# A change to a kernel

A Trainium2 kernel in raw Bass. Each change is traced through the code before it is run; then its result is given, and at the end why.

## The inputs

From the reference program:

~~~python
kernel_name = 'mk_xattn_ffn_d4_seqx_r4_c5ddf2'
~~~

The reference program's inputs, by name, type and shape:

~~~text
x: float32 [8, 256, 256]
ctx_768: float32 [8, 256, 192]
L0_xattn_Wv: float32 [128, 256]
L0_xattn_bv: float32 [128]
L0_xattn_Wt: float32 [128, 192]
L0_xattn_bt: float32 [128]
L0_ffn_shared_up: float32 [2, 128, 256]
L0_ffn_shared_down: float32 [2, 256, 128]
L0_ffn_routed_up: float32 [16, 128, 256]
L0_ffn_routed_down: float32 [16, 256, 128]
L0_ffn_router_w: float32 [16, 256]
L1_xattn_Wq: float32 [256, 1024]
L1_xattn_Wk: float32 [192, 1024]
L1_xattn_Wv: float32 [192, 1024]
L1_xattn_Wo: float32 [1024, 256]
L1_xattn_bo: float32 [256]
L1_ffn_w_gate: float32 [1024, 256]
L1_ffn_w_up: float32 [1024, 256]
L1_ffn_w_down: float32 [256, 1024]
L2_xattn_Wq: float32 [256, 512]
L2_xattn_Wk: float32 [192, 512]
L2_xattn_Wv: float32 [192, 512]
L2_xattn_Wo: float32 [512, 256]
L2_xattn_bo: float32 [256]
L2_ffn_Wv: float32 [256, 256]
L2_ffn_bv: float32 [256]
L2_ffn_Wg: float32 [8, 256]
L2_ffn_bg: float32 [8]
L2_ffn_Wp: float32 [8, 8, 256]
L2_ffn_alpha: float32 []
L2_ffn_g_r: float32 [8]
L2_ffn_b_r: float32 [8]
L2_ffn_g_c: float32 [8]
L2_ffn_b_c: float32 [8]
L2_ffn_W1: float32 [8, 32, 256]
L2_ffn_b1: float32 [8, 32]
L2_ffn_W2: float32 [8, 256, 32]
L2_ffn_b2: float32 [8, 256]
L3_xattn_W_d2v: float32 [256, 192]
L3_xattn_b_d2v: float32 [256]
L3_xattn_W_img: float32 [256, 256]
L3_xattn_b_img: float32 [256]
L3_xattn_W_txt: float32 [256, 256]
L3_xattn_b_txt: float32 [256]
L3_xattn_W_att0: float32 [128, 256]
L3_xattn_b_att0: float32 [128]
L3_xattn_W_att1: float32 [128, 256]
L3_xattn_b_att1: float32 [128]
L3_xattn_W_f1: float32 [1024, 512]
L3_xattn_b_f1: float32 [1024]
L3_xattn_W_f2: float32 [256, 1024]
L3_xattn_b_f2: float32 [256]
L3_ffn_Wr: float32 [256, 8]
L3_ffn_br: float32 [8]
L3_ffn_W1: float32 [8, 256, 1024]
L3_ffn_b1: float32 [8, 1024]
L3_ffn_W2: float32 [8, 1024, 256]
L3_ffn_b2: float32 [8, 256]
~~~

## The kernel

This version passes the check below. Parts that the changes do not touch are left out, as marked.

~~~python
import concourse.bass as bass
from concourse import mybir
from concourse.alu_op_type import AluOpType as ALU
from contextlib import ExitStack
F32 = mybir.dt.float32
BF16 = mybir.dt.bfloat16
ACT = mybir.ActivationFunctionType
AX = mybir.AxisListType.X
ds = bass.ds
P = 128
D = 256
KD = D // P
DC = 192
B, S = 8, 256
T = B * S
# ... lines 16 to 19 left out
HALF_C = DC - P
# ... lines 21 to 26 left out
class Order:
    def __init__(self, sem):
        self.sem, self.n, self.loop = sem, 0, None
# ... lines 30 to 35 left out
    def mark(self, ins):
        self.n += 1
        return ins.then_inc(self.sem, 1)
    def wait(self, eng):
        eng.wait_ge(self.sem, self.n if self.loop is None else self.loop[0] * self.loop[1] + self.n)
# ... lines 41 to 43 left out
def stage(emit):
    def scoped(K):
# ... lines 46 to 49 left out
        outer, K.sem = K.sem, take
        emit(K)
        K.sem = outer
# ... lines 53 to 55 left out
def load_rows(eng, dst, src, sem):
    rows = src.shape[0]
    full = rows // P
    eng.dma_start(dst[:, 0:full, :], src[0:full * P, :].rearrange("(k p) n -> p k n", p=P)).then_inc(sem, 16)
    if rows % P:
        eng.dma_start(dst[0:rows % P, full, :], src[full * P:rows, :]).then_inc(sem, 16)
        return 32
    return 16
def start(K):
    nc, a = K.nc, K.a
    loaded, id0 = K.sem("start_loaded"), K.sem("start_ident")
    with nc.Block() as block:
        @block.sync
        def _(sp):
# ... lines 70 to 75 stand in the diff
            pool.memset(K.ones[:], 1.0)
            pool.memset(K.round[:], ROUND)
            pool.wait_ge(id0, 1)
            pool.affine_select(out=K.ident[:], in_=K.ident[:], compare_op=ALU.not_equal, fill=1.0, base=0,
                               pattern=[[-1, P]], channel_multiplier=1).then_inc(id0, 1)
            pool.wait_ge(id0, 2)
            pool.tensor_copy(K.identb[:], K.ident[:])
def finish(K):
    stored = K.sem("stored")
    with K.nc.Block() as block:
        @block.sync
        def _(sp):
            sp.dma_start(K.a["out"].rearrange("b (h p) d -> p (b h) d", p=P), K.X[:]).then_inc(stored, 16)
            sp.wait_ge(stored, 16)
def layernorm(K, name, load=None, quant=None):
    nc, X, XT = K.nc, K.X, K.XT
    with ExitStack() as ctx:
        def sb(n, shape, dt=F32):
            return ctx.enter_context(nc.sbuf_tensor(f"{name}_{n}", shape, dt))
        G = TPC
# ... lines 96 to 106 left out
        stats, std_ok, coef_ok = K.sem(name + "_stats"), K.sem(name + "_std"), K.sem(name + "_coef")
        xn_ready, t_done, t_read = K.sem(name + "_xn"), K.sem(name + "_tdone"), K.sem(name + "_tread")
        q_ready = K.sem(name + "_q") if quant else None
        with nc.Block() as block:
            if load:
                @block.sync
                def _(sp):
                    load(sp)
            @block.vector
            def _(dve):
                o = K.dve_order
                with dve.Fori(0, NT // G) as g:
                    for j in range(G):
                        dve.bn_stats(st[:, ds(g * G + j, 1), :], X[:, ds(g * G + j, 1), :]).then_inc(stats, 1)
# ... lines 121 to 131 left out
                with dve.Fori(0, NT // G) as g:
                    if quant:
# ... lines 134 to 137 left out
                        o.mark(dve.tensor_copy(inv127[:, ds(g * G, G)], amax[:]))
# ... lines 139 to 145 left out
                    else:
                        for k in range(KD):
                            dve.wait_ge(t_done, KD * g + k + 1)
                            dve.tensor_copy(XT[:, k, ds(g * CH, CH)], K.bank[k][:]).then_inc(t_read, 1)
            @block.scalar
            def _(act):
                act.wait_ge(coef_ok, 1)
                act.activation(std, var, ACT.Sqrt).then_inc(std_ok, 1)
                act.wait_ge(coef_ok, 2)
                with act.Fori(0, NT // G) as g:
                    act.wait_ge(q_ready, g) if quant else act.wait_ge(t_done, KD * g)
                    for j in range(G):
                        act.activation(xn[:, j, :], X[:, ds(g * G + j, 1), :], ACT.Identity,
                                       bias=nmr[:, ds(g * G + j, 1)], scale=rstd[:, ds(g * G + j, 1)]).then_inc(xn_ready, 1)
                    if quant:
                        for k in range(KD):
                            act.wait_ge(t_done, KD * g + k + 1)
                            act.activation(XQT[:, k, ds(g * CH, CH)], K.bank[k][:, 0:CH // 2].bitcast(BF16), ACT.Copy).then_inc(t_read, 1)
            @block.tensor
            def _(pe):
                src, ident = (xq, K.identb) if quant else (xn, K.ident)
                with pe.Fori(0, NT // G) as g:
                    if quant:
                        pe.wait_ge(q_ready, g + 1)
                    else:
                        pe.wait_ge(xn_ready, G * (g + 1))
                    pe.wait_ge(t_read, KD * g)
                    for k in range(KD):
                        out = K.bank[k][:, 0:CH // 2].bitcast(BF16) if quant else K.bank[k][:]
                        for j in range(G):
                            last = pe.transpose(out[:, j * P:(j + 1) * P], src[:, j, k * P:(k + 1) * P], ident[:])
                        last.then_inc(t_done, 1)
@stage
def l0_cosine(K):
    nc, a, X, XT, CT, bank = K.nc, K.a, K.X, K.XT, K.CT, K.bank
    HV = 128
    with ExitStack() as ctx:
        def sb(n, shape, dt=F32):
            return ctx.enter_context(nc.sbuf_tensor("l0x_" + n, shape, dt))
        wv, wt, bv, bt = sb("wv", [P, KD, HV]), sb("wt", [P, 2, HV]), sb("bv", [P, 1]), sb("bt", [P, 1])
        vT, tT, sq = sb("vT", [P, CH]), sb("tT", [P, CH]), sb("sq", [P, 2, CH])
        norm, rn, lim, cos = sb("norm", [P, 2 * TPC]), sb("rn", [P, 2 * TPC]), sb("lim", [P, TPC, S]), sb("cos", [P, TPC, S])
        loaded = K.sem("l0x_loaded")
        def load(sp):
            load_rows(sp, wv, a["L0_xattn_WvT"], loaded)
# ... lines 191 to 195 left out
        proj, sides, norms, roots, recips, dots, added = (
            K.sem("l0x_" + n) for n in ("proj", "sides", "norms", "roots", "recips", "dots", "added"))
        with nc.Block() as block:
            @block.tensor
            def _(pe):
                with pe.Fori(0, NC) as c:
                    pe.wait_ge(sides, 4 * c)
                    for k in range(KD):
                        pe.matmul(bank[0][:], wv[:, k, :], XT[:, k, ds(c * CH, CH)], start=k == 0, stop=k == 1)
                    pe.matmul(bank[1][:], wt[:, 0, :], CT[:, 0, ds(c * CH, CH)], start=True, stop=False)
                    pe.matmul(bank[1][:], wt[0:HALF_C, 1, :], CT[0:HALF_C, 1, ds(c * CH, CH)], start=False,
# ... lines 207 to 218 left out
                    for j in range(TPC):
                        b, i = j // 2, j % 2
                        last = pe.matmul(bank[4 + b][:, i * S:(i + 1) * S], vT[:, j * P:(j + 1) * P],
                                         tT[:, b * S:(b + 1) * S], start=True, stop=True)
                    last.then_inc(dots, 1)
            @block.scalar
            def _(act):
                with act.Fori(0, NC) as c:
                    act.wait_ge(proj, c + 1)
                    act.wait_ge(dots, c)
                    act.activation(sq[:, 0, :], bank[0][:], ACT.Square, bias=bv[:]).then_inc(sides, 1)
                    act.activation(sq[:, 1, :], bank[1][:], ACT.Square, bias=bt[:]).then_inc(sides, 1)
                    act.activation(vT[:], bank[0][:], ACT.Identity, bias=bv[:]).then_inc(sides, 1)
                    act.activation(tT[:], bank[1][:], ACT.Identity, bias=bt[:]).then_inc(sides, 1)
                    act.wait_ge(norms, c + 1)
                    act.activation(norm[:], bank[2][:, 0:2 * TPC], ACT.Sqrt).then_inc(roots, 1)
            @block.vector
            def _(dve):
                o = K.dve_order
                with dve.Fori(0, NC) as c:
# ... lines 239 to 242 left out
                    for j in range(TPC):
                        b = j // 2
                        o.mark(dve.tensor_scalar(lim[:, j, :], bank[3][:, b * S:(b + 1) * S], rn[:, j:j + 1],
                                                 1.0 / COS_EPS, ALU.mult, ALU.min))
                    o.wait(dve)
                    for j in range(TPC):
                        b, i = j // 2, j % 2
                        o.mark(dve.tensor_tensor(cos[:, j, :], bank[4 + b][:, i * S:(i + 1) * S], lim[:, j, :], ALU.mult))
                    o.wait(dve)
                    for j in range(TPC):
                        xt = X[:, ds(c * TPC + j, 1), :]
# ... lines 254 to 267 left out
def router(K, name, E, k, w, bias, gates, over_all):
    nc, XT, bank = K.nc, K.XT, K.bank
    with ExitStack() as ctx:
        def sb(n, shape, dt=F32):
            return ctx.enter_context(nc.sbuf_tensor(f"{name}_{n}", shape, dt))
# ... lines 273 to 275 left out
        lg, cp, tr, sh, xp = (K.sem(f"{name}_{n}") for n in ("logits", "copied", "turned", "shifted", "exp"))
        with nc.Block() as block:
            @block.tensor
            def _(pe):
                with pe.Fori(0, NC) as c:
                    pe.wait_ge(cp, c)
                    for kk in range(KD):
                        last = pe.matmul(bank[0][0:E, :], w[:, kk, :], XT[:, kk, ds(c * CH, CH)], start=kk == 0, stop=kk == 1)
                    last.then_inc(lg, 1)
                pe.wait_ge(cp, NC)
                for t in range(NT):
                    last = pe.transpose(bank[1][:, t * E:(t + 1) * E], lT[:, t * P:(t + 1) * P], K.ident[0:E, 0:E])
                last.then_inc(tr, 1)
            @block.scalar
            def _(act):
                with act.Fori(0, NC) as c:
                    act.wait_ge(lg, c + 1)
                    if bias is None:
                        act.activation(lT[:, ds(c * CH, CH)], bank[0][0:E, :], ACT.Copy).then_inc(cp, 1)
                    else:
                        act.activation(lT[:, ds(c * CH, CH)], bank[0][0:E, :], ACT.Identity, bias=bias).then_inc(cp, 1)
                act.wait_ge(sh, 1)
                act.activation(ex[:], ex[:], ACT.Exp).then_inc(xp, 1)
# ... lines 299 to 321 left out
def experts(K, name, E, HT, up, down, b1, func, gates):
    nc, X, XT, bank = K.nc, K.X, K.XT, K.bank
    H = HT * P
# ... lines 325 to 328 left out
    with ExitStack() as ctx:
        def sb(n, shape, dt=F32):
            return ctx.enter_context(nc.sbuf_tensor(f"{name}_{n}", shape, dt))
# ... lines 332 to 334 left out
        up_done, h_done, y_done, added = (K.sem(f"{name}_{n}") for n in ("updone", "hdone", "ydone", "added"))
        loaded = [K.sem(f"{name}_loaded{s}") for s in range(2)]
# ... lines 337 to 343 left out
        with nc.Block() as block:
            @block.sync
            def _(sp):
                def load(e, s):
                    sp.dma_start(wu[s][:], up[ds(e, 1), :, :].rearrange("e (k p) n -> p (e k) n", p=P)).then_inc(loaded[s], 16)
                    sp.dma_start(wd[s][:], down[ds(e, 1), :, :].rearrange("e (k p) n -> p (e k) n", p=P)).then_inc(loaded[s], 16)
                for s in range(2):
                    load(s, s)
                with sp.Fori(0, E // 2 - 1) as pair:
                    for s in range(2):
                        sp.wait_ge(y_done, 2 * NC * (pair * 2 + s + 1) + 2 * (NP - 1))
                        load(pair * 2 + 2 + s, s)
            @block.tensor
            def _(pe):
                pe.sem_inc(y_done, 2 * (NP - 1)) if NP > 1 else None
                with pe.Fori(0, E // 2) as pair:
                    for s in range(2):
                        def chunk(c, par):
                            n = (pair * 2 + s) * NC + c
                            pe.wait_ge(loaded[s], 32 * (pair + 1))
                            for m in range(HT):
                                b = par if small else m % UB
                                pe.wait_ge(h_done, n * HT + m + 1)
                                for k in range(KD):
                                    last = pe.matmul(bank[b][:], wu[s][:, k, m * P:(m + 1) * P], XT[:, k, ds(c * CH, CH)],
# ... lines 369 to 382 left out
            def _(act):
                act.sem_inc(h_done, UB)
                with act.Fori(0, E // 2) as pair:
                    for s in range(2):
                        def chunk(c, par):
                            n = (pair * 2 + s) * NC + c
                            act.wait_ge(y_done, 2 * n)
                            for m in range(HT):
                                b = par if small else m % UB
                                act.wait_ge(up_done, n * HT + m + 1)
                                bias = {} if b1 is None else {"bias": b1(m, pair * 2 + s)}
                                act.activation(h[:, par, m, :], bank[b][:], func, **bias).then_inc(h_done, 1)
                        chunks(act, chunk)
            @block.vector
            def _(dve):
                dve.sem_inc(added, TPC * NP)
                with dve.Fori(0, E // 2) as pair:
                    for s in range(2):
                        def chunk(c, par):
                            n = (pair * 2 + s) * NC + c
                            dve.wait_ge(added, (n + NP) * TPC)
                            for half in range(2):
                                dve.wait_ge(y_done, 2 * (n + NP - 1) + half + 1)
                                for i in range(2):
                                    t = c * TPC + half * 2 + i
                                    xt = X[:, ds(t, 1), :].rearrange("p a d -> p (a d)")
# ... lines 409 to 412 left out
def l0_ffn(K):
    nc, a = K.nc, K.a
    E, NS = 16, 2
    with ExitStack() as ctx:
        w = ctx.enter_context(nc.sbuf_tensor("l0f_wr", [P, KD, E], F32))
        gates = ctx.enter_context(nc.sbuf_tensor("l0f_gates", [P, NT, NS + E], F32))
        loaded = K.sem("l0f_loaded")
# ... lines 420 to 425 left out
            def _(pool):
                pool.memset(gates[:, :, 0:NS], 1.0)
        router(K, "l0r", E, 4, w, None, gates[:, :, NS:NS + E], True)
        experts(K, "l0e", NS + E, 1, a["L0_ffn_upT"], a["L0_ffn_downT"], None, ACT.Gelu,
                lambda t, e: gates[:, ds(t, 1), ds(e, 1)].rearrange("p a e -> p (a e)"))
def cross_attention(K, name, H, wq_d, wk_d, wv_d, wo_d, bo_d):
    nc, a, X, XT, CT, bank = K.nc, K.a, K.X, K.XT, K.CT, K.bank
    DH = 64
    HP, G, QT = H // 2, H // 8, S // P
    Q = HP + 2 * G
    R = 2 * G + 1
    sc, tp, ob, pj = bank[0:2], bank[2:4], bank[4:6], bank[6:8]
    with ExitStack() as ctx:
        def sb(n, shape, dt=F32):
            return ctx.enter_context(nc.sbuf_tensor(f"{name}_{n}", shape, dt))
# ... lines 441 to 447 stand in the diff
        pt = sb("pt", [P, 2, 2 * S])
        sums, rsum = sb("sums", [P, QT, H]), sb("rsum", [P, QT, 8])
        o, oT, tmp = sb("o", [P, QT, H * DH]), sb("oT", [P, QT, HP, P]), sb("tmp", [P, QT, D])
        loaded = K.sem(name + "_loaded")
        def load(sp):
            n = load_rows(sp, wq, wq_d, loaded) + load_rows(sp, wk, wk_d, loaded) + load_rows(sp, wv, wv_d, loaded)
            n += load_rows(sp, wo, wo_d, loaded)
            sp.dma_start(bo[:], bo_d.rearrange("(a n) -> a n", a=1).partition_broadcast(P)).then_inc(loaded, 16)
            sp.wait_ge(loaded, n + 16)
        layernorm(K, name + "_ln", load)
        ctb_ready, pj_done, pj_read = (K.sem(f"{name}_{x}") for x in ("ctb", "pjdone", "pjread"))
        s_done, max_done, exp_done, t_done, pt_ready, pv_done = (
# ... lines 460 to 466 stand in the diff
            vp(0)
            with eng.Fori(0, B - 1) as b:
                if order:
                    order.begin(b, per_trip)
                main(b), qkp(b + 1), drain(b), vp(b + 1), tail(b)
                if order:
                    order.end(B - 1)
            main(B - 1), drain(B - 1), tail(B - 1)
        def nothing(b):
            pass
        with nc.Block() as block:
            @block.gpsimd
# ... lines 479 to 499 stand in the diff
                        n = HP + u
# ... lines 501 to 516 stand in the diff
                    pe.wait_ge(exp_done, 2 * (n + 1) + EC)
                    pe.wait_ge(pt_ready, n)
                    for kt in range(2):
                        for q in range(QT):
                            c = (kt * QT + q) * P
                            last = pe.transpose(tp[h % 2][:, c:c + P], pr[:, h % 2, q, kt * P:(kt + 1) * P], K.ident[:])
                    last.then_inc(t_done, 1)
                def values(b, h):
                    n = b * H + h
                    g = h // 8
                    pe.wait_ge(pt_ready, n + 2)
                    if h == 0:
                        pe.wait_ge(pj_read, (b + 1) * Q + 1)
                    for q in range(QT):
                        if h % 8 == 0:
                            pe.wait_ge(o_read[q], b * R + g)
                        for kt in range(2):
                            c = (kt * QT + q) * P
                            last = pe.matmul(ob[q][:, (h % 8) * DH:(h % 8 + 1) * DH], pt[:, h % 2, c:c + P],
                                             v[:, kt, h * DH:(h + 1) * DH], start=kt == 0, stop=kt == 1)
# ... lines 537 to 544 left out
                def drain(b):
                    turn(b, H - 1)
                    values(b, H - 2)
                    values(b, H - 1)
                def tail(b):
                    for g in range(G):
                        for q in range(QT):
                            pe.wait_ge(o_read[q], b * R + G + g)
                            for i in range(4):
                                last = pe.transpose(ob[q][:, i * P:(i + 1) * P], o[:, q, (g * 4 + i) * P:(g * 4 + i + 1) * P], K.ident[:])
                            last.then_inc(o_ready[q], 1)
                    for q in range(QT):
                        pe.wait_ge(o_read[q], b * R + 2 * G)
# ... lines 558 to 563 stand in the diff
                act.sem_inc(pj_read, 1)
                act.sem_inc(exp_done, EC)
                def copy_qk(b):
# ... lines 567 to 574 stand in the diff
                        n = HP + u
                        act.wait_ge(pj_done, b * Q + n + 1)
                        act.activation(v[:, u % 2, (u // 2) * CH:(u // 2 + 1) * CH], pj[n % 2][:], ACT.Copy).then_inc(pj_read, 1)
                def main(b):
                    for h in range(H):
                        n = b * H + h
                        act.wait_ge(max_done, n + 1)
                        act.wait_ge(t_done, n)
                        if h % 8 == 0:
                            act.wait_ge(rs_done, b * G + h // 8)
                        for q in range(QT):
                            act.activation(pr[:, h % 2, q, :], sc[h % 2][:, q * S:(q + 1) * S], ACT.Exp, bias=nmax[:, h % 2, q:q + 1],
                                           accum_out=sums[:, q, h:h + 1]).then_inc(exp_done, 1)
                schedule(act, copy_qk, copy_v, main, nothing, nothing)
# ... lines 589 to 594 stand in the diff
                if RC:
                    dve.sem_inc(rs_done, RC)
                def maximum(b, h):
                    n = b * H + h
                    dve.wait_ge(s_done, n + 1)
                    dve.wait_ge(exp_done, 2 * n)
                    dve.tensor_reduce(nmax[:, h % 2, :], sc[h % 2][:].rearrange("p (q s) -> p q s", q=QT), AX, ALU.max,
                                      negate=True).then_inc(max_done, 1)
                def copy_turned(b, h):
                    n = b * H + h
                    dve.wait_ge(t_done, n + 2)
                    dve.wait_ge(pv_done, n)
                    dve.tensor_copy(pt[:, h % 2, :], tp[h % 2][:]).then_inc(pt_ready, 1)
                def normalise(b, g):
                    dve.wait_ge(pv_done, b * H + 8 * (g + 1) + 1)
                    dve.wait_ge(o_read[QT - 1], b * R + g)
                    dve.reciprocal(rsum[:], sums[:, :, g * 8:(g + 1) * 8]).then_inc(rs_done, 1)
                    dve.wait_ge(rs_done, b * G + g + 1 + RC)
                    for q in range(QT):
                        dve.tensor_tensor(o[:, q, g * CH:(g + 1) * CH].rearrange("p (h d) -> p h d", d=DH),
                                          ob[q][:].rearrange("p (h d) -> p h d", d=DH),
                                          rsum[:, q, :].unsqueeze(2).to_broadcast([P, 8, DH]), ALU.mult).then_inc(o_read[q], 1)
# ... lines 617 to 626 left out
                def tail(b):
# ... lines 628 to 634 left out
                    for q in range(QT):
                        dve.wait_ge(o_read[q], (b + 1) * R)
                        xt = X[:, ds(b * QT + q, 1), :]
# ... lines 638 to 645 left out
def ternary(K, name, weights, ones_bank=None):
    nc = K.nc
    with ExitStack() as ctx:
# ... lines 649 to 652 left out
        summed, total, ready = K.sem(name + "_summed"), K.sem(name + "_total"), K.sem(name + "_thr")
        loaded = [K.sem(f"{name}_loaded{i}") for i in range(n_w)]
        with nc.Block() as block:
            @block.sync
            def _(sp):
                for i, (w, src, _, _) in enumerate(weights):
                    load_rows(sp, w, src, loaded[i])
            @block.vector
            def _(dve):
# ... lines 662 to 675 left out
                for i, (w, src, _, scale) in enumerate(weights):
                    count = src.shape[0] * src.shape[1]
                    o.mark(dve.tensor_scalar(scale, K.bank[0][:, i:i + 1], 1.0 / count, 1e-5, ALU.mult, ALU.max))
                o.wait(dve)
                for i, (_, _, _, scale) in enumerate(weights):
                    o.mark(dve.tensor_scalar(thr[:, 0, i:i + 1], scale, 0.5, None, ALU.mult))
                    o.mark(dve.tensor_scalar(thr[:, 1, i:i + 1], scale, -0.5, None, ALU.mult))
# ... lines 683 to 693 left out
            def _(pe):
                pe.wait_ge(summed, 1)
                pe.matmul(K.bank[0][:, 0:n_w], K.ones[:], asum[:], start=True, stop=True).then_inc(total, 1)
def row_parts(rows):
    full = rows // P
    parts = [(slice(0, P), slice(0, full))]
    return parts + ([(slice(0, rows % P), slice(full, full + 1))] if rows % P else [])
@stage
def l1_ffn(K):
# ... lines 703 to 705 left out
    with ExitStack() as ctx:
        def sb(n, shape, dt=F32):
            return ctx.enter_context(nc.sbuf_tensor("l1f_" + n, shape, dt))
        qg, qu, qd = sb("qg", [P, KD, N], BF16), sb("qu", [P, KD, N], BF16), sb("qd", [P, KN, D], BF16)
        scale = sb("scale", [P, 3])
        XQ, inv = sb("xq_t", [P, KD, T], BF16), sb("inv", [P, NT])
        with ExitStack() as wctx:
            wg, wu, wd = (wctx.enter_context(nc.sbuf_tensor("l1f_" + n, s, F32)) for n, s in
                          (("wg", [P, KD, N]), ("wu", [P, KD, N]), ("wd", [P, KN, D])))
            ternary(K, "l1t", [(wg, a["L1_ffn_w_gateT"], qg, scale[:, 0:1]), (wu, a["L1_ffn_w_upT"], qu, scale[:, 1:2]),
                               (wd, a["L1_ffn_w_downT"], qd, scale[:, 2:3])])
# ... lines 717 to 721 left out
        gate_done, up_done, gate_ok, h_ok, q_ok, turned, hT_ok, y_done, added, scl_ok = (
            K.sem("l1f_" + n) for n in ("gate", "up", "gateok", "hok", "qok", "turned", "htok", "ydone", "added", "sclok"))
        gb, ub, tb, yb = bank[0:2], bank[2:4], bank[4], bank[5]
        with nc.Block() as block:
            @block.tensor
            def _(pe):
                def products(out, q, t):
                    for half in range(2):
                        for k in range(KD):
                            last = pe.matmul(out[half][:], XQ[:, k, ds(t * P, P)], q[:, k, half * CH:(half + 1) * CH],
# ... lines 732 to 754 left out
            def _(act):
                act.wait_ge(scl_ok, 2)
                with act.Fori(0, NT) as t:
                    act.wait_ge(gate_done, t + 1)
                    act.wait_ge(h_ok, t)
                    act.activation(g[:, 0:CH], gb[0][:], ACT.Silu, scale=sg[:, ds(t, 1)])
                    act.activation(g[:, CH:N], gb[1][:], ACT.Silu, scale=sg[:, ds(t, 1)]).then_inc(gate_ok, 1)
                    act.wait_ge(turned, t + 1)
                    act.wait_ge(y_done, t)
                    act.activation(hT[:].rearrange("p i n -> p (i n)"), tb[:].bitcast(BF16), ACT.Copy).then_inc(hT_ok, 1)
            @block.vector
            def _(dve):
                o = K.dve_order
                dve.tensor_scalar(sg[:], inv[:], scale[:, 0:1], None, ALU.mult).then_inc(scl_ok, 1)
                dve.tensor_scalar(su[:], inv[:], scale[:, 1:2], None, ALU.mult).then_inc(scl_ok, 1)
                dve.wait_ge(scl_ok, 2)
                with dve.Fori(0, NT) as t:
# ... lines 772 to 774 left out
                    for half in range(2):
                        c = slice(half * CH, (half + 1) * CH)
                        ins = dve.scalar_tensor_tensor(h[:, c], ub[half][:], su[:, ds(t, 1)], g[:, c], ALU.mult, ALU.mult)
# ... lines 778 to 781 left out
                    o.mark(dve.tensor_scalar(down[:], hinv[:], scale[:, 2:3], None, ALU.mult))
# ... lines 783 to 787 left out
                    xt = X[:, ds(t, 1), :].rearrange("p a d -> p (a d)")
# ... lines 789 to 791 left out
def l2_ffn(K):
# ... lines 793 to 797 left out
    with ExitStack() as ctx:
        def sb(n, shape, dt=F32):
            return ctx.enter_context(nc.sbuf_tensor("l2f_" + n, shape, dt))
        wv, w1, w2 = sb("wv", [P, KD, D]), sb("w1", [P, KD, N1]), sb("w2", [P, KD, D])
# ... lines 802 to 809 left out
        loaded = K.sem("l2f_loaded")
        def load(sp):
            n = load_rows(sp, wv, a["L2_ffn_WvT"], loaded) + load_rows(sp, w1, a["L2_ffn_W1cat"], loaded)
# ... lines 813 to 821 left out
        v_done, v_ok, s_done, r_ok, css_ok, c_ok, var_ok, std_ok, sh, xp, silu, h_ok, turned, t_ok, y_done, added, al, sg = (
            K.sem("l2f_" + n) for n in names)
        with nc.Block() as block:
            @block.tensor
            def _(pe):
                with pe.Fori(0, NC) as c:
                    pe.wait_ge(t_ok, 3 * c)
                    for m in range(KD):
                        for k in range(KD):
                            last = pe.matmul(bank[m][:], wv[:, k, m * P:(m + 1) * P], XT[:, k, ds(c * CH, CH)], start=k == 0, stop=k == KD - 1)
# ... lines 832 to 846 left out
                    for j in range(TPC):
                        w = slice(j * P, (j + 1) * P)
# ... lines 849 to 856 left out
            def _(act):
                act.wait_ge(al, 1)
                act.activation(alpha[:], alpha[:], ACT.Sigmoid).then_inc(sg, 1)
                with act.Fori(0, NC) as c:
# ... lines 861 to 865 left out
                    act.activation(z[:, 1, :, :].rearrange("p t e -> p (t e)"), css[:], ACT.Sqrt, scale=1.0 / PROJ).then_inc(c_ok, 1)
# ... lines 867 to 872 left out
                    act.activation(weT[:], bank[0][0:E, :], ACT.Copy).then_inc(t_ok, 1)
                    act.activation(hT[:, 0, :], bank[6][:], ACT.Copy).then_inc(t_ok, 1)
            @block.vector
            def _(dve):
# ... lines 877 to 882 left out
                with dve.Fori(0, NC) as c:
# ... lines 884 to 919 left out
                    for j in range(TPC):
                        dve.wait_ge(y_done, TPC * c + TPC)
                        xt = X[:, ds(c * TPC + j, 1), :].rearrange("p a d -> p (a d)")
                        dve.tensor_tensor(xt, xt, bank[2 + j // 2][:, (j % 2) * D:(j % 2 + 1) * D], ALU.add).then_inc(added, 1)
                    o.end(NC)
def global_quant(K, name, items):
# ... lines 926 to 928 left out
    with ExitStack() as ctx:
        def sb(n, shape, dt=F32):
            return ctx.enter_context(nc.sbuf_tensor(f"{name}_{n}", shape, dt))
        part_max, item_max = sb("pmax", [P, n_p]), sb("imax", [P, n_i])
        top, inv = sb("top", [n_i, 1]), sb("inv", [P, n_i])
        maxed, turned, topped, spread, inv_ok, scaled = (K.sem(f"{name}_{x}") for x in ("maxed", "turned", "topped", "spread", "inv", "scaled"))
        with nc.Block() as block:
# ... lines 936 to 964 left out
            def _(pe):
                pe.wait_ge(maxed, n_i)
                pe.transpose(K.bank[0][0:n_i, 0:P], item_max[:], K.ident[:]).then_inc(turned, 1)
                pe.wait_ge(topped, 1)
                pe.matmul(K.bank[1][:, 0:n_i], top[:].to_broadcast([n_i, P]), K.ident[0:n_i, 0:n_i], start=True, stop=True).then_inc(spread, 1)
            @block.scalar
            def _(act):
                act.wait_ge(inv_ok, n_i)
                for i, (parts, _) in enumerate(items):
                    for x, q in parts:
                        p = x.shape[0]
                        act.activation(x, x, ACT.Identity, bias=K.round[0:p, :], scale=inv[0:p, i:i + 1]).then_inc(scaled, 1)
def bit_linear(K, name, jobs, relu=False):
# ... lines 978 to 981 left out
    with ExitStack() as ctx:
        scale = ctx.enter_context(nc.sbuf_tensor(name + "_scale", [P, len(jobs)], F32))
        scale_ok, done, read = K.sem(name + "_scale"), K.sem(name + "_done"), K.sem(name + "_read")
        with nc.Block() as block:
            @block.vector
            def _(dve):
                for j, job in enumerate(jobs):
                    dve.tensor_tensor(scale[:, j:j + 1], job[4], job[5], ALU.mult).then_inc(scale_ok, 1)
            @block.tensor
            def _(pe):
                with pe.Fori(0, NC) as c:
                    for u, (j, m) in enumerate(units):
                        q, qw, rows = jobs[j][:3]
                        pe.wait_ge(read, c * len(units) + u + 1)
                        kts = -(-rows // P)
                        for k in range(kts):
                            p = min(P, rows - k * P)
                            last = pe.matmul(K.bank[u % R][:], qw[0:p, k, m * P:(m + 1) * P], q[0:p, k, ds(c * CH, CH)], start=k == 0, stop=k == kts - 1)
                        last.then_inc(done, 1)
            @block.scalar
            def _(act):
                act.sem_inc(read, R)
                act.wait_ge(scale_ok, len(jobs))
                with act.Fori(0, NC) as c:
                    for u, (j, m) in enumerate(units):
                        out, bias = jobs[j][3], jobs[j][6]
                        act.wait_ge(done, c * len(units) + u + 1)
                        act.activation(out[:, m, ds(c * CH, CH)], K.bank[u % R][:], ACT.Relu if relu else ACT.Identity,
                                       bias=bias[:, m:m + 1], scale=scale[:, j:j + 1]).then_inc(read, 1)
def shared_key_attention(K, name, F, kv):
    nc, bank = K.nc, K.bank
    NB, QT, A = 2, S // P, len(kv)
    with ExitStack() as ctx:
        def sb(n, shape, dt=F32):
            return ctx.enter_context(nc.sbuf_tensor(f"{name}_{n}", shape, dt))
        fs, kb, kt = sb("fs", [P, NB, S]), sb("kb", [P, NB, S]), sb("kt", [P, NB, 2, P])
        nmax, sums, rs = sb("nmax", [P, NB * QT]), sb("sums", [P, NB * QT]), sb("rs", [P, NB * QT])
        pr, pt = sb("pr", [P, NB, QT, S]), sb("pt", [P, NB, 2 * S])
        kb_ok, fs_ok, s_done, kt_ok, max_ok, exp_ok, pr_ok, t_done, pt_ok, y_done, added = (
            K.sem(f"{name}_{x}") for x in ("kb", "fs", "sdone", "kt", "max", "exp", "pr", "tdone", "pt", "ydone", "added"))
        with nc.Block() as block:
            @block.gpsimd
            def _(pool):
                with pool.Fori(0, B // NB) as g:
                    for i in range(A):
                        n = g * A + i
                        pool.wait_ge(t_done, n)
                        pool.tensor_copy(kb[:].rearrange("p b s -> p (b s)"), kv[i][:, ds(g * NB * S, NB * S)]).then_inc(kb_ok, 1)
            @block.tensor
            def _(pe):
                with pe.Fori(0, B // NB) as g:
                    for i in range(A):
# ... lines 1034 to 1036 left out
                        for b in range(NB):
                            for q in range(QT):
                                last = pe.matmul(bank[b][:, q * S:(q + 1) * S], fs[:, b, q * P:(q + 1) * P], kb[:, b, :], start=True, stop=True)
# ... lines 1040 to 1055 left out
                        for b in range(NB):
                            pe.wait_ge(pt_ok, NB * n + b + 1)
                            for k in range(2):
                                last = pe.matmul(bank[5][:, b * S:(b + 1) * S], kt[:, b, k, :], pt[:, b, k * S:(k + 1) * S], start=k == 0, stop=k == 1)
                        last.then_inc(y_done, 1)
            @block.scalar
            def _(act):
                with act.Fori(0, B // NB) as g:
                    for i in range(A):
                        n = g * A + i
                        act.wait_ge(t_done, n)
                        for b in range(NB):
                            act.wait_ge(max_ok, NB * n + b + 1)
                            for q in range(QT):
                                x = b * QT + q
                                act.activation(pr[:, b, q, :], bank[b][:, q * S:(q + 1) * S], ACT.Exp, bias=nmax[:, x:x + 1],
                                               scale=D ** -0.5, accum_out=sums[:, x:x + 1]).then_inc(exp_ok, 1)
                        act.wait_ge(s_done, (NB + NB) * n + NB + 1)
                        act.wait_ge(y_done, n)
                        act.activation(kt[:].rearrange("p b k s -> p (b k s)"), bank[2][:], ACT.Copy).then_inc(kt_ok, 1)
            @block.vector
            def _(dve):
                o = K.dve_order
                with dve.Fori(0, B // NB) as g:
                    o.begin(g, A * NB * 3)
                    for i in range(A):
                        n = g * A + i
                        fb = F[:, :, ds(g * NB * S, NB * S)]
                        dve.wait_ge(added, n)
                        dve.tensor_tensor(fs[:].rearrange("p b s -> p (b s)"), fb[:, 0, :], fb[:, 1, :], ALU.add).then_inc(fs_ok, 1)
                        for b in range(NB):
                            dve.wait_ge(s_done, (NB + NB) * n + b + 1)
                            w = slice(b * QT, (b + 1) * QT)
                            o.step(dve, dve.tensor_reduce(nmax[:, w], bank[b][:].rearrange("p (q s) -> p q s", q=QT), AX, ALU.max, negate=True))
                            dve.tensor_scalar(nmax[:, w], nmax[:, w], D ** -0.5, None, ALU.mult).then_inc(max_ok, 1)
                        for b in range(NB):
                            dve.wait_ge(exp_ok, QT * (NB * n + b + 1))
                            w = slice(b * QT, (b + 1) * QT)
# ... lines 1094 to 1107 left out
                        dve.tensor_tensor(fb, fb, bank[5][:].unsqueeze(1).to_broadcast([P, KD, NB * S]), ALU.add).then_inc(added, 1)
                    o.end(B // NB)
@stage
def l3_xattn(K):
    nc, a, X, XT, CT, bank = K.nc, K.a, K.X, K.XT, K.CT, K.bank
    N = 1024
    KN = N // P
    with ExitStack() as ctx:
        def sb(n, shape, dt=F32, c=ctx):
            return c.enter_context(nc.sbuf_tensor("l3x_" + n, shape, dt))
        ws = [("d2v", DC, D), ("img", D, D), ("txt", D, D), ("att0", D, P), ("att1", D, P), ("f1", 2 * D, N), ("f2", N, D)]
        q, scale, bias = {}, sb("wscale", [P, len(ws)]), {}
# ... lines 1120 to 1122 left out
        wsc = {n: scale[:, i:i + 1] for i, (n, _, _) in enumerate(ws)}
        loaded = K.sem("l3x_loaded")
# ... lines 1125 to 1135 left out
        with ExitStack() as c1:
# ... lines 1137 to 1140 left out
            global_quant(K, "l3q0", [([(CT[:, 0, :], qa[:, 0, :]), (CT[0:HALF_C, 1, :], qa[0:HALF_C, 1, :])], s[:, 0:1]),
                                     ([(XT[:, k, :], qa[:, 2 + k, :]) for k in range(KD)], s[:, 1:2])])
            VIS, FUSED = CT, XT
# ... lines 1144 to 1148 left out
            with nc.Block() as block:
                @block.vector
                def _(dve):
                    for k in range(KD):
                        K.dve_order.step(dve, dve.tensor_reduce(avg[:, k, :], IMG[:, k, :].rearrange("p (b s) -> p b s", s=S), AX, ALU.add))
                    dve.tensor_scalar(avg[:], avg[:], 1.0 / S, None, ALU.mult)
# ... lines 1155 to 1161 left out
            with nc.Block() as block:
                @block.vector
                def _(dve):
                    for k in range(KD):
                        dve.tensor_copy(qa[:, 2 + k, :].rearrange("p (b s) -> p b s", s=S), avg_q[:, k, :].unsqueeze(2).to_broadcast([P, B, S]))
# ... lines 1167 to 1170 left out
        y_done, y_read = K.sem("l3x_ydone"), K.sem("l3x_yread")
        with nc.Block() as block:
            @block.tensor
            def _(pe):
                with pe.Fori(0, NT // 2) as g:
                    for i in range(2):
                        pe.wait_ge(y_read, 2 * g + i + 1)
                        for k in range(KN):
                            last = pe.matmul(bank[i][:, 0:D], qh[:, k, ds((g * 2 + i) * P, P)], q["f2"][:, k, :], start=k == 0, stop=k == KN - 1)
                        last.then_inc(y_done, 1)
            @block.vector
            def _(dve):
                o = K.dve_order
                dve.sem_inc(y_read, 2)
                o.step(dve, dve.tensor_tensor(out_scale[:], s[:, 5:6], wsc["f2"], ALU.mult))
                with dve.Fori(0, NT // 2) as g:
                    o.begin(g, 2)
                    for i in range(2):
                        dve.wait_ge(y_done, 2 * g + i + 1)
                        dve.scalar_tensor_tensor(tmp[:, i, :], bank[i][:, 0:D], out_scale[:], bias["f2"][:], ALU.mult, ALU.add).then_inc(y_read, 1)
                        dve.wait_ge(y_read, 2 * g + i + 3)
                        xt = X[:, ds(g * 2 + i, 1), :]
                        o.mark(dve.tensor_tensor(xt, xt, tmp[:, i:i + 1, :], ALU.add))
                    o.wait(dve)
                    o.end(NT // 2)
        hctx.close()
@stage
def l3_ffn(K):
    nc, a, X, bank = K.nc, K.a, K.X, K.bank
    E, N = 8, 1024
    with ExitStack() as ctx:
        def sb(n, shape, dt=F32):
            return ctx.enter_context(nc.sbuf_tensor("l3f_" + n, shape, dt))
        w, br, b1, b2 = sb("wr", [P, KD, E]), sb("br", [E, 1]), sb("b1", [P, E, N // P]), sb("b2", [E, D])
        gates, gT = sb("gates", [P, NT, E]), sb("gT", [E, T])
        loaded = K.sem("l3f_loaded")
# ... lines 1207 to 1214 left out
        turned, copied, biased = (K.sem("l3f_" + n) for n in ("turned", "copied", "biased"))
        with nc.Block() as block:
# ... lines 1217 to 1232 left out
            def _(act):
                for c in range(NC):
                    act.wait_ge(turned, c + 1)
                    act.activation(gT[:, c * CH:(c + 1) * CH], bank[c][0:E, :], ACT.Copy).then_inc(copied, 1)
            @block.vector
            def _(dve):
                for t in range(NT):
                    dve.wait_ge(biased, t - t % 2 + 2)
                    bk = bank[4 + (t // 2) % 4] if t < 2 * TPC else bank[(t // 2) % 4]
                    dve.tensor_tensor(X[:, t, :], X[:, t, :], bk[:, (t % 2) * D:(t % 2 + 1) * D], ALU.add)
        experts(K, "l3e", E, N // P, a["L3_ffn_W1"], a["L3_ffn_W2"],
                lambda m, e: b1[:, ds(e, 1), m], ACT.Relu, lambda t, e: gates[:, ds(t, 1), ds(e, 1)].rearrange("p a e -> p (a e)"))
def build(nc, a, first=0, last=7):
    with ExitStack() as ctx:
        K = Shared()
        K.nc, K.a = nc, a
        K.sem = lambda n: ctx.enter_context(nc.semaphore(n))
        def sb(n, shape, dt=F32):
            return ctx.enter_context(nc.sbuf_tensor(n, shape, dt))
        K.X, K.XT, K.CT = sb("X", [P, NT, D]), sb("XT", [P, KD, T]), sb("CT", [P, 2, T])
        K.ident, K.identb, K.ones = sb("ident", [P, P]), sb("identb", [P, P], BF16), sb("ones", [P, P])
        K.round, K.carry = sb("round", [P, 1]), sb("carry", [P, 1])
        K.bank = [ctx.enter_context(nc.psum_tensor(f"bank{i}", [P, CH], F32)) for i in range(8)]
        K.dve_order, K.act_order, K.pool_order = (Order(K.sem(n)) for n in ("dve_order", "act_order", "pool_order"))
# ... lines 1257 to 1300 left out
    data = arrays(inputs)
# ... lines 1302 to 1306 left out
~~~

## The check

Each version is built for the chip and then run in the instruction-level simulator with its race detector on. The run must end, and the outputs must be finite and agree with the reference within bounds. A version can fail by a data race, a semaphore race, a deadlock, NaN or inf, wrong values, a read of memory that it has not written, or a refusal by the build. The simulator fills memory that was never written with NaN and refuses most reads of bytes that still belong to an earlier tile. The race detector takes semaphore waits and drains, with what follows from them, as order. Queue order serves between TensorE's matmuls and transposes, except in the row-tile case below; on another engine it does not order a compute instruction's write after an earlier compute instruction's read, whatever the distance. It also counts as data races, when nothing orders them, two engines on one PSUM bank and 32-partition quadrant, reads included; two matmuls from different row tiles of one tiling mode into one bank and quadrant; and two Pool instructions in which different Q7 cores both read or both write the same 16 partitions, the cores being counted from each operand's start partition. A wait on an engine's compute instruction covers its earlier compute instructions. Most reads of SBUF or PSUM bytes last written under another tensor's name are refused, padding included.

## Change 1, to the kernel above

~~~diff
--- before.py
+++ after.py
@@ -70,6 +70,9 @@
             sp.dma_start(K.X[:], a["x"].rearrange("b (h p) d -> p (b h) d", p=P)).then_inc(loaded, 16)
             n = 16 + load_rows(sp, K.CT, a["ctxT"], loaded)
             sp.wait_ge(loaded, n)
+        @block.vector
+        def _(dve):
+            dve.memset(K.CT[HALF_C:P, 1, :], 0.0)
         @block.gpsimd
         def _(pool):
             pool.memset(K.ident[:], 0.0).then_inc(id0, 1)
@@ -441,7 +444,7 @@
         wq, wk, wv = sb("wq", [P, KD, H * DH]), sb("wk", [P, 2, H * DH]), sb("wv", [P, 2, H * DH])
         wo, bo = sb("wo", [P, HP, D]), sb("bo", [P, D])
         ctb = sb("ctb", [P, 2, S])
-        qk = sb("qk", [P, HP, 2 * S])
+        qk = sb("qk", [P, HP, 3 * S])
         v = sb("v", [P, 2, H * DH])
         nmax = sb("nmax", [P, 2, QT])
         pr = sb("pr", [P, 2, QT, S])
@@ -460,7 +463,7 @@
             K.sem(f"{name}_{x}") for x in ("sdone", "maxdone", "expdone", "tdone", "ptready", "pvdone"))
         o_ready = [K.sem(f"{name}_oready{q}") for q in range(QT)]
         o_read = [K.sem(f"{name}_oread{q}") for q in range(QT)]
-        rs_done = K.sem(name + "_rsdone")
+        rs_done, zeroed = K.sem(name + "_rsdone"), K.sem(name + "_zeroed")
         EC, RC = 2, G - 1
         def schedule(eng, qkp, vp, main, drain, tail, order=None, per_trip=0):
             qkp(0)
@@ -479,21 +482,20 @@
             def _(pool):
                 def copy_context(b):
                     pool.wait_ge(pj_done, Q * b)
-                    pool.tensor_copy(ctb[:, 0, :], CT[:, 0, ds(b * S, S)]).then_inc(ctb_ready, 1)
-                    pool.tensor_copy(ctb[0:HALF_C, 1, :], CT[0:HALF_C, 1, ds(b * S, S)]).then_inc(ctb_ready, 1)
+                    pool.tensor_copy(ctb[:], CT[:, :, ds(b * S, S)]).then_inc(ctb_ready, 1)
                 with pool.Fori(0, B) as b:
                     copy_context(b)
             @block.tensor
             def _(pe):
                 def qk_products(b):
-                    pe.wait_ge(ctb_ready, 2 * (b + 1))
+                    pe.wait_ge(ctb_ready, b + 1)
                     for p in range(HP):
                         pe.wait_ge(pj_read, b * Q + p)
                         t, w = pj[p % 2], slice(p * P, (p + 1) * P)
                         for k in range(KD):
                             pe.matmul(t[:, 0:S], wq[:, k, w], XT[:, k, ds(b * S, S)], start=k == 0, stop=k == KD - 1)
                         pe.matmul(t[:, S:2 * S], wk[:, 0, w], ctb[:, 0, :], start=True, stop=False)
-                        pe.matmul(t[:, S:2 * S], wk[0:HALF_C, 1, w], ctb[0:HALF_C, 1, :], start=False, stop=True).then_inc(pj_done, 1)
+                        pe.matmul(t[:, S:2 * S], wk[:, 1, w], ctb[:, 1, :], start=False, stop=True).then_inc(pj_done, 1)
                 def v_products(b):
                     for u in range(2 * G):
                         kt, g = u % 2, u // 2
@@ -501,16 +503,15 @@
                         pe.wait_ge(pj_read, b * Q + n)
                         t, w = pj[n % 2], slice(g * CH, (g + 1) * CH)
                         pe.matmul(t[:], ctb[:, 0, kt * P:(kt + 1) * P], wv[:, 0, w], start=True, stop=False)
-                        pe.matmul(t[:], ctb[0:HALF_C, 1, kt * P:(kt + 1) * P], wv[0:HALF_C, 1, w], start=False,
+                        pe.matmul(t[:], ctb[:, 1, kt * P:(kt + 1) * P], wv[:, 1, w], start=False,
                                   stop=True).then_inc(pj_done, 1)
                 def scores(b, h):
                     n = b * H + h
                     pe.wait_ge(pj_read, b * Q + h // 2 + 2)
                     pe.wait_ge(exp_done, 2 * n)
-                    r = slice((h % 2) * DH, (h % 2 + 1) * DH)
                     for q in range(QT):
-                        last = pe.matmul(sc[h % 2][:, q * S:(q + 1) * S], qk[r, h // 2, q * P:(q + 1) * P],
-                                         qk[r, h // 2, S:2 * S], start=True, stop=True)
+                        last = pe.matmul(sc[h % 2][:, q * S:(q + 1) * S], qk[:, h // 2, (h % 2) * S + q * P:(h % 2) * S + (q + 1) * P],
+                                         qk[:, h // 2, 2 * S:3 * S], start=True, stop=True)
                     last.then_inc(s_done, 1)
                 def turn(b, h):
                     n = b * H + h
@@ -558,6 +559,7 @@
                         for p in range(HP):
                             last = pe.matmul(ob[q][:, 0:D], oT[:, q, p, :], wo[:, p, :], start=p == 0, stop=p == HP - 1)
                         last.then_inc(o_ready[q], 1)
+                pe.wait_ge(zeroed, 4)
                 schedule(pe, qk_products, v_products, main, drain, tail)
             @block.scalar
             def _(act):
@@ -567,8 +569,10 @@
                     act.wait_ge(s_done, H * b)
                     for p in range(HP):
                         act.wait_ge(pj_done, b * Q + p + 1)
-                        act.activation(qk[:, p, 0:S], pj[p % 2][:, 0:S], ACT.Copy, scale=DH ** -0.5)
-                        act.activation(qk[:, p, S:2 * S], pj[p % 2][:, S:2 * S], ACT.Copy).then_inc(pj_read, 1)
+                        for i in range(2):
+                            r = slice(i * DH, (i + 1) * DH)
+                            act.activation(qk[r, p, i * S:(i + 1) * S], pj[p % 2][r, 0:S], ACT.Copy, scale=DH ** -0.5)
+                        act.activation(qk[:, p, 2 * S:3 * S], pj[p % 2][:, S:2 * S], ACT.Copy).then_inc(pj_read, 1)
                 def copy_v(b):
                     act.wait_ge(pv_done, H * b + 1)
                     for u in range(2 * G):
@@ -589,6 +593,11 @@
             @block.vector
             def _(dve):
                 order = K.dve_order
+                dve.memset(wk[HALF_C:P, 1, :], 0.0).then_inc(zeroed, 1)
+                dve.memset(wv[HALF_C:P, 1, :], 0.0).then_inc(zeroed, 1)
+                for i in range(2):
+                    other = slice((1 - i) * DH, (2 - i) * DH)
+                    dve.memset(qk[other, :, i * S:(i + 1) * S], 0.0).then_inc(zeroed, 1)
                 dve.sem_inc(pt_ready, 1)
                 dve.sem_inc(t_done, 1)
                 dve.sem_inc(pv_done, 1)
~~~

### Trace

1. Hunks in order.
 - `start` gains a DVE block that writes `K.CT[HALF_C:P, 1, :]`, which is partitions 64 to 127 of slab 1.
 - `qk` grows from `[P, HP, 2 * S]` to `[P, HP, 3 * S]`.
 - A semaphore `zeroed` is added.
 - The Pool copies become one copy of `ctb[:]`, with one increment of `ctb_ready` per batch.
 - The PE waits for `b + 1` instead of `2 * (b + 1)`, and the second context matmuls of both product functions take all 128 partitions.
 - `scores` contracts over 128 partitions, with the query at column `(h % 2) * S + q * P` and the key at `2 * S:3 * S`.
 - `pe.wait_ge(zeroed, 4)` stands before the PE schedule.
 - ACT writes the query in two 64-partition pieces and the key whole.
 - DVE gains four memsets at its head.

2. `start`: does the memset collide with the load? `load_rows(sp, K.CT, a["ctxT"], loaded)` has 192 rows, so full = 1. It writes `dst[:, 0:1, :]` and then `dst[0:64, 1:2, :]`, roughly speaking. The memset covers partitions 64 to 127 of slab 1, so no byte is shared. The memset has no increment. In the same block `pool.tensor_copy(K.identb[:], K.ident[:])` also ends without one, and its result is read only in later blocks, so the hand-over to a later block is the block's end. The first reader of the new bytes is Pool, inside `cross_attention`, at least one full layernorm block later. The block-end mechanism itself is not printed, but `start` is the first block and a load block with its own DMA wait stands between.

3. Does anything else write those CT bytes before Pool reads them? Printed CT uses are `CT[0:HALF_C, 1, ...]` in the cosine stage (a read) and `(CT[0:HALF_C, 1, :], qa[0:HALF_C, 1, :])` in the third layer's `global_quant`, which rewrites in place only partitions 0 to 63 of slab 1. The zeros survive. The tensor name stays `CT`, so the read is not under a foreign name.

4. Pool copy: `pool.tensor_copy(ctb[:], CT[:, :, ds(b * S, S)])`. Shapes are [128, 2, 256] on both sides, both SBUF and both fp32. Each Q7 core reads and writes its own 16 partitions. At trip 0 the wait is 0 and `ctb_ready` becomes 1. At b = 3 it becomes 4, and at b = 7 it becomes 8. PE waits are 1, 4 and 8, which agree. Overwriting: `pool.wait_ge(pj_done, Q * b)`. Each batch's products increment HP times in `qk_products` and 2G times in `v_products`, which is Q in total. At b = 1 the wait Q is met only by the last `v_products` matmul of batch 0, the last reader of `ctb`. Two successive Pool writes are also ordered through this chain, because PE waited for the first.

5. The 128-partition context matmuls read `wk[:, 1, w]`, `wv[:, 1, w]` and `ctb[:, 1, :]`. Who writes partitions 64 to 127? For `ctb` it is the Pool copy from zeroed CT. For the weights it is `dve.memset(wk[HALF_C:P, 1, :], 0.0)` and the `wv` twin. The weight DMAs wrote slab 0 and partitions 0 to 63 of slab 1 in the layernorm block, where `sp.wait_ge(loaded, n + 16)` closes them. The memsets do not touch those partitions. The added products are 0 times 0, so no NaN enters. The accumulation groups are as before: start on slab 0 and stop on slab 1, with the same output columns.

6. `zeroed`: DVE increments once for `wk`, once for `wv` and twice in `for i in range(2)`, so 4 in all. Only DVE increments it, and the wait asks for the total. The memsets have no wait ahead of them on DVE, so PE's wait cannot close a cycle. A PE wait before `schedule` covers every later matmul in that queue, across the loop.

7. `qk` coverage, with S = 256.
 - i = 0: ACT writes partitions 0 to 63, columns 0 to 255. DVE `other` is `slice(64, 128)` on the same columns.
 - i = 1: ACT writes partitions 64 to 127, columns 256 to 511. DVE `other` is `slice(0, 64)`.
 - The key: ACT writes all partitions, columns 512 to 767.
 
 Every byte of each p has exactly one writer engine. DVE and ACT write in the same columns, but never in the same partitions, so there is no conflict. ACT never rewrites the zero halves, so they persist through all eight batches.

8. `scores` value, h = 0: stationary `qk[:, 0, 0:128]` has the query in partitions 0 to 63 and zero below. The moving `qk[:, 0, 512:768]` has both heads' keys. The sum is the first head's 64 products plus zeros. For h = 1, q = 1 the columns are 256 + 128 = 384 to 511, which hold query rows 128 to 255 of the second head, with partitions 0 to 63 zero. The last head, h = H - 1, uses h // 2 = HP - 1, which is inside `qk`. The scale `DH ** -0.5` still applies to the query alone. The result is the same attention score. The output is 256 columns at `q * S`, inside one bank.

9. Ordering of the ACT pieces: could PE see a key without a query half? PE waits `pj_read` at `b * Q + h // 2 + 2`. ACT gave one increment up front, so for h = 0, b = 0 the value 2 means the first pair's last activation. That increment sits on the key copy, issued after both query pieces, and the check states that a wait on a compute instruction covers the engine's earlier compute instructions. Reuse of `pj[p % 2]`: PE's wait `b * Q + p` with the bias means copy p - 2 has finished, all three reads included. Each piece reads PSUM partitions starting at 0 or 64 and writes SBUF at the same partitions, which is legal for ACT. ACT reads one `pj` bank while PE fills the other.

10. Overwriting `qk` for the next batch: `act.wait_ge(s_done, H * b)`. For copy b = 1 the value H is reached after the last score of batch 0, so all 128-partition reads have finished. The ACT write after its own older write passes through the same wait, because PE had waited for that write.

11. Row tiles: the earlier half-partition score matmuls sat at partitions 0 and 64. All are now full height, so PE queue order among them is not put in question. The new DVE memsets have no inputs, so the Vector-engine hang condition about two SBUF inputs in different quadrants does not apply.

12. Space: growth is HP * 1 KiB per partition. With sixteen heads that is 8 KiB. X, XT and CT take 48 KiB and the attention tensors come to about 93 KiB, far from the roughly 208 KiB usable that the Trainium skill's SBUF page gives.

13. Weighing: the riskiest new access is the 128-partition read of `qk` in `scores`, half of which comes from DVE and half from ACT. It is closed by `pe.wait_ge(zeroed, 4)` together with the `pj_read` wait. What remains is the unprinted PE `main` body and the block end. The forecast is that the version passes.

Verdict before the run: it passes the check (chance of passing: 93 in 100).

### Result

The version passed the check.

## Why change 1 passed

A near version failed with a data race:

~~~text
RaceCondition: Serialization hazard (Pool instruction with Q7 core 4 writing SBUF partitions 64-79 then Pool instruction with Q7 core 0 writing SBUF partitions 64-79): the earlier instruction is Pool instruction #7 and engine Pool is only synchronized with Pool instructions through #4 when the current instruction issues; two Q7 cores both reading, or both writing, the same 16 SBUF partitions at the same time can corrupt data and hang the Pool engine (seen on trn2 hardware). Make the Pool engine wait for the earlier instruction's completion before it issues the current one.
Earlier instruction:
I-60 :  PL Memset out=[dt.float32@round_set:[[1, 128], [1, 1]]] mode=Const constant=1262485504 
[cut]
~~~

From that version to this one:

~~~diff
--- before.py
+++ after.py
@@ -71,4 +71,7 @@
             n = 16 + load_rows(sp, K.CT, a["ctxT"], loaded)
             sp.wait_ge(loaded, n)
+        @block.vector
+        def _(dve):
+            dve.memset(K.CT[HALF_C:P, 1, :], 0.0)
         @block.gpsimd
         def _(pool):
@@ -76,5 +79,4 @@
             pool.memset(K.ones[:], 1.0)
             pool.memset(K.round[:], ROUND)
-            pool.memset(K.CT[HALF_C:P, 1, :], 0.0)
             pool.wait_ge(id0, 1)
             pool.affine_select(out=K.ident[:], in_=K.ident[:], compare_op=ALU.not_equal, fill=1.0, base=0,
@@ -482,9 +484,4 @@
                     pool.wait_ge(pj_done, Q * b)
                     pool.tensor_copy(ctb[:], CT[:, :, ds(b * S, S)]).then_inc(ctb_ready, 1)
-                pool.memset(wk[HALF_C:P, 1, :], 0.0).then_inc(zeroed, 1)
-                pool.memset(wv[HALF_C:P, 1, :], 0.0).then_inc(zeroed, 1)
-                for i in range(2):
-                    other = slice((1 - i) * DH, (2 - i) * DH)
-                    pool.memset(qk[other, :, i * S:(i + 1) * S], 0.0).then_inc(zeroed, 1)
                 with pool.Fori(0, B) as b:
                     copy_context(b)
@@ -597,4 +594,9 @@
             def _(dve):
                 order = K.dve_order
+                dve.memset(wk[HALF_C:P, 1, :], 0.0).then_inc(zeroed, 1)
+                dve.memset(wv[HALF_C:P, 1, :], 0.0).then_inc(zeroed, 1)
+                for i in range(2):
+                    other = slice((1 - i) * DH, (2 - i) * DH)
+                    dve.memset(qk[other, :, i * S:(i + 1) * S], 0.0).then_inc(zeroed, 1)
                 dve.sem_inc(pt_ready, 1)
                 dve.sem_inc(t_done, 1)
~~~

The easiest place to break was the engine that zeroes `K.CT[HALF_C:P, 1, :]`. Rule, from the check and the message: two Pool instructions whose different Q7 cores both write the same 16 partitions, with no completion wait or explicit drain between them, are a hazard, even on different bytes. Cores are counted from the operand's start partition.

The near version put `pool.memset(K.CT[HALF_C:P, 1, :], 0.0)` right after `pool.memset(K.round[:], ROUND)`. The message names the `round_set` memset, with core 4 on partitions 64-79. The later instruction is cut off. It is likely the CT memset: starting at partition 64, it gives 64-79 to core 0. The `pool.wait_ge(id0, 1)` came only afterwards.

The near version's `wk`, `wv` and first `qk` Pool memsets also started at 64, and the `ctb` copy after them starts at 0, so the same hazard is likely there; not run separately.

Here all five memsets are on DVE, and every printed Pool operand in the changed blocks starts at partition 0, so each 16-partition group keeps one core. The zeros still arrive: four memsets each carry `.then_inc(zeroed, 1)`, and `pe.wait_ge(zeroed, 4)` precedes the PE schedule.

On a chip. No chip run of this version is shown, and a pass in the simulator leaves that open.

The trace in hindsight. Steps 4 to 8 decide it: Pool works from partition 0, and every newly contracted row is written, counted and waited for. Step 4's "Each Q7 core reads and writes its own 16 partitions" is right because both operands start at 0, though the start-partition reason is not given, and step 13 does not name the Pool risk. The `zeroed` count of 1 + 1 + 2 = 4, the columns 384 to 511, and the 48 and about 93 KiB sums recount correctly.

Step 3's list of printed CT uses is incomplete: `VIS, FUSED = CT, XT` in `l3_xattn` gives the whole of CT a second name, and the lines that use `VIS` are left out, so "The zeros survive" is not shown past that line. 

Step 12's "sixteen heads" is not printed as H, but follows from `L1_xattn_Wq` of [256, 1024], `wq` of `H * DH` columns and `DH = 64`. Step 2's block-end hand-over and step 3's CT uses rest partly on left-out lines. The pass settles the hand-over for the simulator.

To carry over. When zeroing or copying the upper partitions of a tile, check which engine does it: a Pool operand starting at partition 64 next to one starting at 0 that reaches the same partitions, both read or both written, puts different Q7 cores on the same 16 partitions unless a completion wait or an explicit drain separates them.
